# A change to a kernel

A Trainium2 kernel in raw Bass. Each change is traced through the code before it is run; then its result is given, and at the end why.

## The kernel

This version passes the check below. Parts that the changes do not touch are left out, as marked.

~~~python
from contextlib import ExitStack
import concourse.bass as bass
from concourse import mybir
F32 = mybir.dt.float32
BF16 = mybir.dt.bfloat16
I32 = mybir.dt.int32
F16 = mybir.dt.float16
ALU = mybir.AluOpType
ACT = mybir.ActivationFunctionType
P = 128
EPS = 1e-5
def gnn(nc, x, src, dst, W1, b1, W2, b2, We1, be1, We2, be2, Wn1, bn1, Wn2, bn2, out):
    N, D = x.shape
    E = src.shape[0]
    EP = 125
    ET = E // EP
    assert EP * ET == E and D == P
    B = 4
    GN = B * P
    G = -(-N // GN)
    NP = G * GN
    LASTP = (N - (G - 1) * GN) // B
    assert LASTP * B == N - (G - 1) * GN and G % 2 == 0
    TRASH = N
    with ExitStack() as ctx:
        def sb(name, shape, dt=F32):
            return ctx.enter_context(nc.sbuf_tensor(name, shape, dt))
        def ps(name, shape, dt=F32):
            return ctx.enter_context(nc.psum_tensor(name, shape, dt))
        def own(name):
            return ctx.enter_context(nc.semaphore(name))
        def table(name, cols=D):
            return nc.dram_tensor(name, [NP, cols], F32, kind="Internal").ap()
# ... lines 34 to 36 left out
        norm_tab = nc.dram_tensor("norm_tab", [P * G * B, 1], F32, kind="Internal").ap()
        deg_tab = nc.dram_tensor("deg_tab", [G * B, P], F32, kind="Internal").ap()
        SLOTS = P
        early = sb("early", [P, G, 2, D])
        early_flat = early[:, :, :, :].rearrange("p g h d -> p (g h d)")
        taken = [0]
        def within(cols, dt=F32):
            taken[0] += cols
            part = early_flat[:, taken[0] - cols:taken[0]]
            return part if dt == F32 else part.bitcast(dt)
# ... lines 47 to 60 left out
        deg_out = sb("deg_out", [P, G * B])
        deg_in = sb("deg_in", [P, G * B])
        nsrc = sb("nsrc", [P, G * B])
# ... lines 64 to 97 left out
        pA = [ps(f"pA{k}", [P, 512]) for k in range(2)]
# ... lines 99 to 104 left out
        def sem(name):
            return ctx_sem.enter_context(nc.semaphore(name))
# ... lines 107 to 121 left out
        ctx_sem.close()
        def tiles(eng, body):
            body(0)
            with eng.Fori(1, ET) as t:
                body(t)
        def wait(eng, semaphore, value):
            if not (isinstance(value, int) and value <= 0):
                eng.wait_ge(semaphore, value)
        def groups(eng, body):
            body(0, 0, 0)
            body(1, 1, 0)
            with eng.Fori(1, G // 2 - 1) as i:
                body(2 * i, 0, i)
                body(2 * i + 1, 1, i)
            body(G - 2, 0, G // 2 - 1)
            body(G - 1, 1, G // 2 - 1)
        def rows_of(t, g):
            return t.rearrange("(g p i) d -> g p i d", p=P, i=B)[bass.ds(g, 1)].rearrange("g p i d -> (g p) i d")
        SLOTS = P
        HN = GN // 2
        T = 2 * G
        WIN = HN + SLOTS
        CS = 100
        CW = WIN + CS
        CL = (E - CW) // CS + 1
        KEY = 1 << 16
        win_tab = [nc.dram_tensor(f"win_tab{k}", [CL + 1, CW], I32, kind="Internal").ap() for k in range(2)]
        vpart_tab = nc.dram_tensor("vpart_tab", [6, D], BF16, kind="Internal").ap()
        deg16_tab = nc.dram_tensor("deg16_tab", [G * B, P], BF16, kind="Internal").ap()
        regular_i = sb("regular_i", [1, 4], I32)
        upper = sb("upper", [P, P])
        edge_f, loop, rank = code[0:2], code[2], code[3]
        off1 = sb("off1", [P, 1])
        check = sb("check", [P, 8])
        verdict = sb("verdict", [1, 8])
        tile_first = sb("tile_first", [P, 2, G])
        below = sb("below", [EP, 5, 2, G], BF16)
        onesb = sb("onesb", [P, P], BF16)
        first_win = sb("first_win", [P, 2])
        first_i = sb("first_i", [P, 2], I32)
        my_first = sb("my_first", [P, 2])
        taken[0] = 0
        def halved(t):
            return t.rearrange("p (h w) -> p h w", h=2)
        win_i = [halved(within(2 * CW, I32)) for k in range(2)]
        win_f = [halved(within(2 * CW)) for k in range(2)]
        wa, wb = halved(within(2 * CW)), halved(within(2 * CW))
        taken[0] = 0
        keys = sb("keys", [P, 2, SLOTS])
        kT = sb("kT", [P, 2, G], I32)
        t0 = sb("t0", [P, 2, G], I32); t1 = sb("t1", [P, 2, G], I32); t2 = sb("t2", [P, 2, G], I32)
        sidx = sb("sidx", [P, 2, G], I32)
        didx = sb("didx", [P, 2, G], I32)
        nidx = sb("nidx", [P, 2, G], I32)
# ... lines 176 to 182 left out
        def rows4(k):
            return late[:, k, :].rearrange("p (i d) -> p i d", i=B)
# ... lines 185 to 203 left out
        fo = go + [rows4(4), rows4(5)]
        fst = [sb(f"fst{r}", [P, B, 6]) for r in range(4)]
        fmv = [sb(f"fmv{r}", [P, B, 2]) for r in range(4)]
        fsd = [sb(f"fsd{r}", [P, B]) for r in range(4)]
        frs = [sb(f"frs{r}", [P, B]) for r in range(4)]
        fnm = [sb(f"fnm{r}", [P, B]) for r in range(4)]
        ranked = own("ranked"); rank_off = own("rank_off"); win_built = own("win_built"); below_set = own("below_set")
        counted = own("counted"); first_set = own("first_set"); win_in = own("win_in"); checked = own("checked"); check_sum = own("check_sum")
        verdict_set = own("verdict_set")
        keys_set = own("keys_set"); keys_turned = own("keys_turned"); slots_set = own("slots_set")
        f_hot = own("f_hot"); f_hist = own("f_hist"); f_hp = own("f_hp"); f_in = own("f_in"); f_recip = own("f_recip"); f_norm = own("f_norm")
        f_degt = own("f_degt"); f_deg16 = own("f_deg16"); f_tabs = own("f_tabs"); f_fuse_pe = own("f_fuse_pe"); f_fuse = own("f_fuse"); f_parts = own("f_parts"); f_parts_in = own("f_parts_in")
        f_clean = own("f_clean"); norm_saved = own("norm_saved"); early_in = own("early_in")
        class Phase:
            def __init__(self, s):
                def four(name):
                    return [own(f"{name}_{s}_{r}") for r in range(4)]
                self.x_in = four("rows_of_group")
                self.x2_in = four("x_of_group") if s == 1 else None
                self.d_in = four("degrees_of_group") if s == 2 else None
                self.gathered = four("gathered")
                self.stored = four("stored")
                self.col_set = own(f"col_set_{s}")
                self.hot_set = own(f"hot_set_{s}")
                self.summed = own(f"summed_{s}")
                self.evacuated = own(f"evacuated_{s}")
                self.mixed = own(f"mixed_{s}")
                self.scaled_msg = own(f"scaled_msg_{s}") if s == 0 else None
                self.scaled = own(f"scaled_{s}")
                self.rsum = own(f"rsum_{s}")
                self.radd = own(f"radd_{s}")
                self.hid = own(f"hid_{s}")
                self.hidact = own(f"hidact_{s}")
                self.outp = own(f"outp_{s}")
                self.posted = own(f"posted_{s}")
                self.rooted = own(f"rooted_{s}")
                self.recip = own(f"recip_{s}")
                self.inverted = own(f"inverted_{s}")
                self.result = own(f"result_{s}")
        phases = [Phase(s) for s in range(3)]
        LOADS = 2 + 8 + 2 + 4 + 2
        def v3(t):
            return t.rearrange("p (i d) -> p i d", i=B)
        class At:
            def __init__(self, g, r, u):
                self.g, self.r, self.u = g, r, u
                self.b = r % 2
        def pipeline(eng, body, lead, lag, peel=1):
            def fixed(j):
                def at(d):
                    g = j + d
                    return At(g, g % 4, g // 4) if 0 <= g < G else None
                return at
            def turning(i, jm):
                def at(d):
                    k = jm + d
                    return At(4 * i + k, k % 4, i + k // 4)
                return at
            for j in range(-lead, 4 * peel):
                body(fixed(j))
            turns = (G - lead) // 4
            with eng.Fori(peel, turns) as i:
                for jm in range(4):
                    body(turning(i, jm))
            for j in range(4 * turns, G + lag):
                body(fixed(j))
        def after(eng, semaphore, at, back=0):
            wait(eng, semaphore, at.g + (1 - back))
        def landed(eng, semaphore, at, dmas=1, back=0):
            wait(eng, semaphore[at.r], at.u * (16 * dmas) + 16 * dmas * (1 - back))
        def tables_complete(eng, s):
            for r in range(4):
                eng.wait_ge(phases[s].stored[r], 16 * len(range(r, G, 4)))
        def slow_sync(sp):
            sp.wait_ge(zero_set, 1)
            nz = 0
# ... lines 280 to 285 left out
            sp.wait_ge(norm_ready, 2)
            sp.dma_start(norm_tab.rearrange("(p c) o -> p (c o)", p=P), nsrc[:, :]).then_inc(tabs_saved, 16)
            sp.wait_ge(deg_saved, 4)
            for c in range(4):
# ... lines 290 to 295 left out
                def load(g, b, u, s=s):
                    wait(sp, group_out[b], s * (G // 2) + u)
                    sp.dma_start(ga[b][:, :, :], rows_of(agg_tab[s], g)).then_inc(a_in[s][b], 16)
                    if s == 1:
                        if isinstance(g, int) and g == G - 1:
                            sp.dma_start(gx[b][0:LASTP, :, :], x[(G - 1) * GN:N, :].rearrange("(p i) d -> p i d", i=B)).then_inc(x_in[s][b], 16)
                        else:
                            sp.dma_start(gx[b][:, :, :], x[bass.ds(g * GN, GN), :].rearrange("(p i) d -> p i d", i=B)).then_inc(x_in[s][b], 16)
                    if s == 2:
                        sp.dma_start(gx[b][:, :, :], rows_of(x1_tab, g)).then_inc(x_in[s][b], 16)
                        sp.dma_start(gd[b][:, :], deg_tab.rearrange("(g i) p -> g (i p)", i=B)[bass.ds(g, 1), :]).then_inc(d_in[b], 16)
                groups(sp, load)
        def slow_pool(pool):
            nc.gpsimd.memset(zero[:, :], 0.0).then_inc(zero_set, 1)
            pool.wait_ge(zeroed, 16 * 42)
            pool.wait_ge(tabs_saved, 16 * 5)
            feat = [x, hs_tab, x1_tab]
            for s in range(3):
# ... lines 314 to 316 left out
                def edges(t, s=s):
                    nc.gpsimd.tensor_copy(col[:, 0:1], src_i[:, bass.ds(t, 1)])
                    nc.gpsimd.tensor_copy(col[:, 1:2], dst_i[:, bass.ds(t, 1)])
                    nc.gpsimd.tensor_copy(col[:, 2:3], nidx_i[:, bass.ds(t, 1)]).then_inc(col_ready, 1)
                    pool.wait_ge(col_ready, t + 1 + s * ET)
                    pool.sem_inc(held, 1)
                    nc.gpsimd.indirect_dma_start(out=rows[:, 0, :], out_offset=None, in_=feat[s][:, :],
                                                 in_offset=bass.IndirectOffsetOnAxis(ap=col[:, 0:1], axis=0)).then_inc(rows_in, 16)
                    if s == 0:
                        nc.gpsimd.indirect_dma_start(out=nrow[:, :], out_offset=None, in_=norm_tab[:, :],
                                                     in_offset=bass.IndirectOffsetOnAxis(ap=col[:, 2:3], axis=0)).then_inc(nrow_in, 16)
                    if s == 2:
                        nc.gpsimd.indirect_dma_start(out=rows[:, 1, :], out_offset=None, in_=feat[s][:, :],
                                                     in_offset=bass.IndirectOffsetOnAxis(ap=col[:, 1:2], axis=0)).then_inc(rows2_in, 16)
                    pool.wait_ge(scat_ready, t + 1 + s * ET)
                    pool.wait_ge(comb_ready, t + 1 + s * ET)
                    pool.sem_inc(held, 1)
                    nc.gpsimd.indirect_dma_start(out=agg_tab[s][:, :], out_offset=bass.IndirectOffsetOnAxis(ap=scat_i[:, 0:1], axis=0),
                                                 in_=comb[:, :], in_offset=None, compute_op=ALU.add).then_inc(scattered, 16)
                    pool.wait_ge(scattered, 16 * t + (16 + s * ET * 16))
                tiles(pool, edges)
        def slow_vector(dve, n, step):
# ... lines 339 to 345 left out
            step(nc.vector.tensor_copy(dst_f[:, :], dst_i[:, :]))
            def hots(b, t, u):
                wait(dve, hist_done, u)
                for k in range(2):
                    nc.vector.tensor_scalar(hot[b][0:EP, k, :], iota_c[0:EP, 0:P], code[2 * k][:, bass.ds(t, 1)], None, ALU.is_equal)
                    last = nc.vector.tensor_scalar(hotc[b][0:EP, k, :], iota_c[0:EP, :], code[2 * k + 1][:, bass.ds(t, 1)], None, ALU.is_equal)
                last.then_inc(hot_ready, 1)
# ... lines 353 to 376 left out
            for s in range(3):
                def edges(t, s=s, n0=n[0]):
# ... lines 379 to 383 left out
                    dve.wait_ge(dst_spread, t + 1 + s * ET)
                    nc.vector.tensor_scalar(same[:, :], pA[0][0:EP, 0:EP], cnt[:, 2:3], None, ALU.is_equal).then_inc(same_ready, 1)
                    dve.wait_ge(same_ready, t + 1 + s * ET)
                    nc.vector.tensor_tensor_reduce(out=junk[:, :], in0=same[:, :], in1=lower[0:EP, 0:EP], scale=1.0, scalar=0.0,
# ... lines 388 to 408 left out
                def bc(v, g):
                    return v[:, bass.ds(g * B, B)].rearrange("p (i o) -> p i o", o=1).to_broadcast([P, B, D])
                def bd(v):
                    return v[:, :].rearrange("p (o d) -> p o d", o=1).to_broadcast([P, B, D])
# ... lines 413 to 416 left out
                    def link(ins):
                        c[0] += 1
                        ins.then_inc(chain, 1)
                        dve.wait_ge(chain, g * per + (base + c[0]))
                    def v3(t):
                        return t.rearrange("p (i d) -> p i d", i=B)
# ... lines 423 to 455 left out
        def slow_scalar(act):
            act.wait_ge(fuse_dve, 1)
            nc.scalar.activation(nsrc[:, :], nsrc[:, :], ACT.Sqrt).then_inc(norm_ready, 1)
            nc.scalar.activation(ndst[:, :], ndst[:, :], ACT.Sqrt).then_inc(norm_ready, 1)
            for s in range(3):
# ... lines 461 to 463 left out
                    def edges(t):
                        act.wait_ge(edge_turned, t + 1)
                        nc.scalar.copy(edT[:, :, :], pB[0][:, 0:2 * EP].rearrange("p (k e) -> p k e", k=2)).then_inc(edge_copied, 1)
                    tiles(act, edges)
                def pre(g, b, u, s=s):
                    act.wait_ge(turned, s * G + g + 1)
                    nc.scalar.copy(aT[b][:, :], pA[b][:, :]).then_inc(copied, 1)
                    if s == 2:
                        nc.scalar.copy(xT[b][:, :], pC[b][:, :]).then_inc(copied, 1)
# ... lines 473 to 487 left out
        def slow_tensor(pe):
            def hist(b, t, i, start=False, stop=False):
                pe.wait_ge(hot_ready, t + 1)
                for k in range(2):
                    last = nc.tensor.matmul(pA[k][:, 0:G * B], hot[b][0:EP, k, :], hotc[b][0:EP, k, :], start=start, stop=stop)
                return last
            hist(0, 0, 0, start=True)
            hist(1, 1, 0).then_inc(hist_done, 1)
            with pe.Fori(1, ET // 2 - 1) as i:
                hist(0, 2 * i, i)
                hist(1, 2 * i + 1, i).then_inc(hist_done, 1)
            hist(0, ET - 2, 0)
            hist(1, ET - 1, 0, stop=True).then_inc(hist_done, 1)
            pe.wait_ge(fuse_dve, 1)
            for c in range(4):
# ... lines 503 to 511 left out
            for s in range(3):
                def edges(t, s=s):
                    pe.wait_ge(dst_spread, t + 1 + s * ET)
                    nc.tensor.transpose(pA[0][0:EP, 0:EP], dstB[:, :], ident[0:EP, 0:EP]).then_inc(dst_turned, 1)
                    if s == 2:
                        pe.wait_ge(rows_in, 16 * t + (16 + s * ET * 16))
# ... lines 518 to 522 left out
                        nc.tensor.matmul(pC[0][0:EP, 0:D], edT[:, 0, :], we1a[:, :], start=True, stop=False)
                        nc.tensor.matmul(pC[0][0:EP, 0:D], edT[:, 1, :], we1b[:, :], start=False, stop=True).then_inc(edge_mlp, 1)
                    pe.wait_ge(same_ready, t + 1 + s * ET)
                    if s == 1:
# ... lines 527 to 533 left out
                def mm(g, b, u, s=s):
# ... lines 535 to 549 left out
                    else:
                        pe.wait_ge(copied, 2 * g + (2 * G + 2))
                        nc.tensor.matmul(pB[b][:, :], wn1a[:, :], xT[b][:, :], start=True, stop=False)
                        nc.tensor.matmul(pB[b][:, :], wf[:, :], aT[b][:, :], start=False, stop=False)
                        pe.wait_ge(d_in[b], 16 * u + 16)
                        nc.tensor.matmul(pB[b][:, :], vrow[:, :], gd[b][:, :], start=False, stop=True).then_inc(mult, 1)
                        pe.wait_ge(hidden, g + 1)
                        for i in range(B):
                            last = nc.tensor.matmul(pD[b][:, i * P:(i + 1) * P], mT[b][:, i * P:(i + 1) * P], wn2[:, :], start=True, stop=True)
                        last.then_inc(mult2, 1)
                groups(pe, mm)
        def fast_sync(sp):
            sp.wait_ge(f_norm, 2)
            sp.dma_start(norm_tab.rearrange("(p c) o -> p (c o)", p=P), nsrc[:, :]).then_inc(norm_saved, 16)
            for s in range(3):
                ph = phases[s]
                if s:
                    tables_complete(sp, s - 1)
                if s == 1:
                    sp.wait_ge(f_deg16, 4)
                    for c in range(4):
                        m = min(P, G * B - c * P)
                        sp.dma_start(deg16_tab[c * P:c * P + m, :], degT16[0:m, c, :]).then_inc(f_tabs, 16)
                    sp.wait_ge(f_parts, 1)
                    sp.dma_start(vpart_tab.rearrange("(o k) d -> o k d", o=1), vparts[:, :, :]).then_inc(f_parts_in, 16)
                    sp.wait_ge(f_parts_in, 16)
                    sp.dma_start(vp3[:, :, :], vpart_tab.rearrange("(k v) d -> k v d", v=2)).then_inc(f_parts_in, 16)
                if s == 2:
                    sp.wait_ge(f_tabs, 16 * 4)
                lag = 6
                def load(g, rows, table, arrived):
                    if table is x and isinstance(g.g, int) and g.g == G - 1:
                        sp.dma_start(rows[g.r][0:LASTP, :, :], x[(G - 1) * GN:N, :].rearrange("(p i) d -> p i d", i=B)).then_inc(arrived[g.r], 16)
                    else:
                        sp.dma_start(rows[g.r][:, :, :], table[bass.ds(g.g * GN, GN), :].rearrange("(p i) d -> p i d", i=B)).then_inc(arrived[g.r], 16)
                def body(at, s=s, ph=ph, lag=lag, load=load):
                    g = at(0)
                    if g:
                        if s == 0:
                            after(sp, ph.hot_set, g, 4)
                        elif s == 1:
                            after(sp, ph.summed, g, 4)
                        else:
                            after(sp, ph.posted, g, 4)
                            after(sp, ph.hid, g, 4)
                        sp.sem_inc(held, 1)
                        load(g, fx, (x, hs_tab, x1_tab)[s], ph.x_in)
                        if s == 2:
                            sp.dma_start(fd[g.r][:, :], deg16_tab.rearrange("(g i) p -> g (i p)", i=B)[bass.ds(g.g, 1), :].to_broadcast([3, GN])).then_inc(ph.d_in[g.r], 16)
                    if s == 1 and at(-1):
                        after(sp, ph.posted, at(-1), 4)
                        sp.sem_inc(held, 1)
                        load(at(-1), fx2, x, ph.x2_in)
                    g = at(-lag)
                    if g:
                        after(sp, ph.result, g)
                        sp.sem_inc(held, 1)
                        if s < 2:
                            sp.dma_start((hs_tab, x1_tab)[s][bass.ds(g.g * GN, GN), :].rearrange("(p i) d -> p i d", i=B), fo[g.r][:, :, :]).then_inc(ph.stored[g.r], 16)
                        elif isinstance(g.g, int) and g.g == G - 1:
                            sp.dma_start(out[(G - 1) * GN:N, :].rearrange("(p i) d -> p i d", i=B), fo[g.r][0:LASTP, :, :]).then_inc(ph.stored[g.r], 16)
                        else:
                            sp.dma_start(out[bass.ds(g.g * GN, GN), :].rearrange("(p i) d -> p i d", i=B), fo[g.r][:, :, :]).then_inc(ph.stored[g.r], 16)
                pipeline(sp, body, 0, lag, 2)
            tables_complete(sp, 2)
        def fast_pool(pool):
            for r in range(4):
                nc.gpsimd.memset(fr[r][:, :, :], 0.0).then_inc(f_clean, 1)
                nc.gpsimd.memset(fn[r][:, :], 0.0).then_inc(f_clean, 1)
            nc.gpsimd.memset(early_flat[:, 12 * CW:], 0.0).then_inc(f_clean, 1)
            pool.wait_ge(f_clean, 9)
            pool.wait_ge(slots_set, 1)
            for g in range(G):
                for h in range(2):
                    nc.gpsimd.indirect_dma_start(out=early[:, g, h, :], out_offset=None, in_=x[:, :],
                                                 in_offset=bass.IndirectOffsetOnAxis(ap=sidx[:, h, g:g + 1], axis=0),
                                                 bounds_check=N - 1, oob_is_err=False).then_inc(early_in, 16)
            pool.wait_ge(norm_saved, 16)
            for s in range(3):
                ph = phases[s]
                if s:
                    tables_complete(pool, s - 1)
                n_rows = 4 if s == 2 else 2
                def body(at, s=s, ph=ph, n_rows=n_rows):
                    g = at(1)
                    if g:
                        landed(pool, ph.gathered, g, n_rows, 1)
                        last = nc.gpsimd.tensor_copy(fcol[g.r][:, 0:2], (sidx if s else nidx)[:, :, bass.ds(g.g, 1)].rearrange("p h o -> p (h o)"))
                        if s == 2:
                            last = nc.gpsimd.tensor_copy(fcol[g.r][:, 2:4], didx[:, :, bass.ds(g.g, 1)].rearrange("p h o -> p (h o)"))
                        last.then_inc(ph.col_set, 1)
                    g = at(0)
                    if g:
                        after(pool, ph.col_set, g)
                        after(pool, ph.summed, g, 4)
                        pool.sem_inc(held, 1)
                        for k in range(n_rows):
                            if s == 0:
                                dest, tab, bound = fn[g.r][:, k:k + 1], norm_tab, P * G * B - 1
                            else:
                                dest, tab, bound = fr[g.r][:, k, :], (None, hs_tab, x1_tab)[s], N - 1
                            nc.gpsimd.indirect_dma_start(out=dest, out_offset=None, in_=tab[:, :],
                                                         in_offset=bass.IndirectOffsetOnAxis(ap=fcol[g.r][:, k:k + 1], axis=0),
                                                         bounds_check=bound, oob_is_err=False).then_inc(ph.gathered[g.r], 16)
                pipeline(pool, body, 1, 0)
        def fast_vector(dve, n):
            def step(ins):
                n[0] += 1
                ins.then_inc(chain, 1)
                dve.wait_ge(chain, n[0])
            for k in range(SLOTS // 8):
                for h in range(2):
                    last = nc.vector.max(keys[0:G, h, 8 * k:8 * k + 8], wa[0:G, h, :])
                step(last)
                if k < SLOTS // 8 - 1:
                    for h in range(2):
                        last = nc.vector.match_replace(wa[0:G, h, :], keys[0:G, h, 8 * k:8 * k + 8], wa[0:G, h, :], -1.0)
                    step(last)
            dve.sem_inc(keys_set, 1)
            dve.wait_ge(keys_turned, 1)
            step(nc.vector.tensor_copy(kT[:, :, :], pA[0][:, 0:T].rearrange("p (h g) -> p h g", h=2)))
            def bits(dest, of, a, b, opa, opb=None):
                step(nc.vector.tensor_scalar(dest[:, :, :], of[:, :, :], a, b, opa, opb) if opb is not None
                     else nc.vector.tensor_scalar(dest[:, :, :], of[:, :, :], a, None, opa))
            SHR, SHL, AND = ALU.logical_shift_right, ALU.logical_shift_left, ALU.bitwise_and
# ... lines 675 to 684 left out
            bits(t1, sidx, 9, 2, SHR, SHL)
            bits(t2, sidx, 3, None, AND)
            step(nc.vector.tensor_tensor(scol[:, :, :], t1[:, :, :], t2[:, :, :], ALU.add))
            step(nc.vector.scalar_tensor_tensor(nidx[:, :, :], srow[:, :, :], float(G * B), scol[:, :, :], ALU.mult, ALU.add))
            dve.sem_inc(slots_set, 1)
            def hots(t, k):
                wait(dve, f_hist, t - 3)
                of = bass.ds(t, 1)
                nc.vector.tensor_scalar(hot[k % 2][:, k // 2, :], iota_b[:, 0:P], srow[:, :, :].rearrange("p h g -> p (h g)")[:, of], None, ALU.is_equal)
                nc.vector.tensor_scalar(hotc[k % 2][:, k // 2, :], iota_c[:, :], scol[:, :, :].rearrange("p h g -> p (h g)")[:, of], None, ALU.is_equal).then_inc(f_hot, 1)
            def places(h):
                step(nc.vector.tensor_tensor(hp[:, :, :], iota_b[:, 0:64].rearrange("p (o q) -> p o q", o=1).to_broadcast([P, G, 64]),
                                             dq[:, h, :].rearrange("p (g o) -> p g o", o=1).to_broadcast([P, G, 64]), ALU.is_equal))
                nc.vector.tensor_tensor(hi[:, :, :], iota_b[:, 0:B].rearrange("p (o q) -> p o q", o=1).to_broadcast([P, G, B]),
                                        di[:, h, :].rearrange("p (g o) -> p g o", o=1).to_broadcast([P, G, B]), ALU.is_equal).then_inc(f_hp, 1)
            dve.wait_ge(f_clean, 9)
            places(0)
            for k in range(4):
                hots(k, k)
            dve.wait_ge(f_in, 1)
            places(1)
            with dve.Fori(1, T // 4) as i:
                for k in range(4):
                    hots(4 * i + k, k)
            dve.wait_ge(f_hist, T)
            dve.wait_ge(f_in, 2)
            step(nc.vector.tensor_scalar(deg_out[:, :], pA[1][:, 0:G * B], 1.0, None, ALU.add))
            step(nc.vector.tensor_scalar(deg_in[:, :], pD[0][:, 0:G * B], 1.0, None, ALU.add))
            nc.vector.reciprocal(nsrc[:, :], deg_out[:, :])
            nc.vector.reciprocal(ndst[:, :], deg_in[:, :]).then_inc(f_recip, 1)
            dve.wait_ge(f_degt, 1)
            for c in range(4):
                m = min(P, G * B - c * P)
                nc.vector.tensor_copy(degT16[0:m, c, :], pB[0][0:m, c * P:(c + 1) * P]).then_inc(f_deg16, 1)
            dve.wait_ge(f_fuse_pe, 1)
            nc.vector.tensor_copy(we2T[:, :], pB[1][:, 0:D])
            nc.vector.tensor_tensor(wes[:, :], we1a[:, :], we1b[:, :], ALU.add).then_inc(f_fuse, 1)
            dve.wait_ge(f_fuse_pe, 2)
            nc.vector.tensor_copy(wf[:, :], pB[1][:, 128:128 + D])
            step(nc.vector.tensor_copy(vrow[:, :], pB[1][0:1, 256:256 + D]))
            for v, row in enumerate((vrow, be1r)):
# ... lines 726 to 730 left out
            dve.sem_inc(f_parts, 1)
            dve.wait_ge(f_norm, 2)
            def per_group(v, g):
                return v[:, bass.ds(g.g * B, B)].rearrange("p (i o) -> p i o", o=1).to_broadcast([P, B, D])
            def bias(v):
                return v[:, :].rearrange("p (o d) -> p o d", o=1).to_broadcast([P, B, D])
            for s in range(3):
# ... lines 738 to 742 left out
                def hot_rows(g, s=s, ph=ph):
                    after(dve, ph.summed if s < 2 else ph.rsum, g, 2)
                    if s == 0:
                        dve.wait_ge(ph.x_in[g.r], 16 * g.u + 16)
                        nc.vector.tensor_tensor(v3(mT[g.b][:, :]), fx[g.r][:, :, :], per_group(nsrc, g), ALU.mult)
                    for h in range(2):
                        c = dcode[:, h, bass.ds(g.g, 1)]
                        last = nc.vector.tensor_scalar(fhot[g.b][:, h, :], iota_b[:, :], c, None, ALU.is_equal)
                    last.then_inc(ph.hot_set, 1)
                def link(g, k, ins, per=per, base=base):
                    ins.then_inc(chain, 1)
                    dve.wait_ge(chain, g.g * per + (base + k))
                def post(g, s=s, ph=ph, link=link):
                    if s == 0:
                        after(dve, ph.scaled, g)
                        link(g, 1, nc.vector.tensor_tensor(z[g.b][:, :, :], z[g.b][:, :, :], bias(b1b), ALU.add))
                        wait(dve, ph.stored[g.r], 16 * g.u)
                        nc.vector.scalar_tensor_tensor(fo[g.r][:, :, :], z[g.b][:, :, :], 0.0, per_group(nsrc, g), ALU.max, ALU.mult).then_inc(ph.result, 1)
                        return
                    if s == 1:
# ... lines 763 to 779 left out
                def invert(g, ph=ph):
                    after(dve, ph.rooted, g)
                    nc.vector.reciprocal(frs[g.r][:, :], fsd[g.r][:, :]).then_inc(ph.recip, 1)
                    after(dve, ph.recip, g)
                    nc.vector.scalar_tensor_tensor(fnm[g.r][:, :], fmv[g.r][:, :, 0], -1.0, frs[g.r][:, :], ALU.mult, ALU.mult).then_inc(ph.inverted, 1)
                def body(at, s=s, ph=ph):
                    if s == 2 and at(0):
                        g = at(0)
                        after(dve, ph.rsum, g)
                        after(dve, ph.scaled, g)
                        after(dve, ph.hid, g, 2)
                        nc.vector.tensor_tensor(aT[g.b][:, :], pC[0][:, :], fs[g.b][:, :], ALU.add).then_inc(ph.radd, 1)
                    if at(3 if s < 2 else 2):
                        hot_rows(at(3 if s < 2 else 2))
                    if at(0 if s < 2 else -1):
                        post(at(0 if s < 2 else -1))
                    if s and at(-1 if s < 2 else -2):
                        invert(at(-1 if s < 2 else -2))
                pipeline(dve, body, 3 if s < 2 else 2, (0, 1, 2)[s])
                n[0] += per * G
        def fast_scalar(act):
            act.wait_ge(f_recip, 1)
            nc.scalar.activation(nsrc[:, :], nsrc[:, :], ACT.Sqrt).then_inc(f_norm, 1)
            nc.scalar.activation(ndst[:, :], ndst[:, :], ACT.Sqrt).then_inc(f_norm, 1)
            act.wait_ge(f_norm, 2)
            act.wait_ge(loaded, 16 * LOADS)
            act.wait_ge(early_in, 16 * T)
            for s in range(3):
                ph = phases[s]
                if s:
                    tables_complete(act, s - 1)
                def normalise(g, ph=ph):
                    after(act, ph.inverted, g)
                    wait(act, ph.stored[g.r], 16 * g.u)
                    for i in range(B):
                        last = nc.scalar.activation(fo[g.r][:, i, :], fy[g.r][:, i, :], ACT.Identity,
                                                    scale=frs[g.r][:, i:i + 1], bias=fnm[g.r][:, i:i + 1])
                    last.then_inc(ph.result, 1)
                def root(g, ph=ph):
                    after(act, ph.posted, g)
                    nc.scalar.activation(fsd[g.r][:, :], fmv[g.r][:, :, 1], ACT.Sqrt, bias=eps[:, 0:1]).then_inc(ph.rooted, 1)
                def evacuate(g, s=s, ph=ph):
                    after(act, ph.summed, g)
                    if s < 2:
                        after(act, ph.mixed, g, 2)
                        nc.scalar.copy(aT[g.b][:, :], pA[g.b][:, :]).then_inc(ph.evacuated, 1)
                    else:
                        after(act, ph.hid, g, 2)
                        nc.scalar.copy(xT[g.b][:, :], pA[0][:, :])
                        nc.scalar.copy(fe[g.b][:, :], pA[1][:, :]).then_inc(ph.evacuated, 1)
                def messages(g, ph=ph):
                    landed(act, ph.gathered, g, 2)
                    after(act, ph.summed, g, 2)
                    for h in range(2):
                        last = nc.scalar.activation(fm[g.b][:, h, :], early[:, bass.ds(g.g, 1), h, :].rearrange("p o d -> p (o d)"),
                                                    ACT.Identity, scale=fn[g.r][:, h:h + 1])
                    last.then_inc(ph.scaled_msg, 1)
                def body(at, s=s, ph=ph, root=root, normalise=normalise, evacuate=evacuate, messages=messages):
                    if s < 2:
                        g = at(0)
                        if g:
                            after(act, ph.mixed, g)
                            after(act, ph.result if s == 0 else ph.posted, g, 2)
                            for i in range(B):
                                last = nc.scalar.activation(z[g.b][:, i, :], pB[g.b][:, i * D:(i + 1) * D], ACT.Identity,
                                                            scale=ndst[:, bass.ds(g.g * B + i, 1)])
                            last.then_inc(ph.scaled, 1)
                        if at(2):
                            evacuate(at(2))
                        if s == 0 and at(3):
                            messages(at(3))
                        if s == 1 and at(-1):
                            root(at(-1))
                        if s == 1 and at(-2):
                            normalise(at(-2))
                        return
                    if at(1):
                        evacuate(at(1))
                    if at(-2):
                        root(at(-2))
                    if at(-3):
                        normalise(at(-3))
                    g = at(1)
                    if g:
                        after(act, ph.mixed, g)
                        after(act, ph.rsum, g, 2)
                        nc.scalar.activation(fm[g.b][:, :, :], pB[1][:, 0:2 * D].rearrange("p (h d) -> p h d", h=2), ACT.Relu)
                        after(act, ph.radd, g, 2)
                        nc.scalar.activation(fs[g.b][:, :], pB[0][:, :], ACT.Relu, bias=be1c[:, 0:1]).then_inc(ph.scaled, 1)
                    g = at(0)
                    if g:
                        after(act, ph.hid, g)
                        after(act, ph.outp, g, 2)
                        nc.scalar.activation(mT[g.b][:, :], pC[1][:, :], ACT.Relu, bias=bn1c[:, 0:1]).then_inc(ph.hidact, 1)
                pipeline(act, body, (3, 2, 1)[s], (0, 2, 3)[s])
        def fast_tensor(pe):
            pe.wait_ge(keys_set, 1)
            for h in range(2):
                last = nc.tensor.transpose(pA[0][:, h * G:(h + 1) * G], keys[0:G, h, :], ident[0:G, 0:G])
            last.then_inc(keys_turned, 1)
            def hist(t, k, start=False, stop=False):
                pe.wait_ge(f_hot, t + 1)
                nc.tensor.matmul(pA[1][:, 0:G * B], hot[k % 2][:, k // 2, :], hotc[k % 2][:, k // 2, :], start=start, stop=stop).then_inc(f_hist, 1)
            def degrees_in(h):
                pe.wait_ge(f_hp, h + 1)
                for g in range(G):
                    last = nc.tensor.matmul(pD[0][64 * h:64 * h + 64, B * g:B * g + B], hp[:, g, :], hi[:, g, :], start=True, stop=True)
                last.then_inc(f_in, 1)
            degrees_in(0)
            for k in range(4):
                hist(k, k, start=k == 0)
            degrees_in(1)
            with pe.Fori(1, T // 4 - 1) as i:
                for k in range(4):
                    hist(4 * i + k, k)
            for k in range(4):
                hist(T - 4 + k, k, stop=k == 3)
            pe.wait_ge(f_recip, 1)
            for c in range(4):
                m = min(P, G * B - c * P)
                last = nc.tensor.transpose(pB[0][0:m, c * P:(c + 1) * P], deg_in[:, c * P:c * P + m], ident[:, :])
            last.then_inc(f_degt, 1)
            nc.tensor.transpose(pB[1][:, 0:D], we2[:, :], ident[:, :]).then_inc(f_fuse_pe, 1)
            pe.wait_ge(f_fuse, 1)
            nc.tensor.matmul(pB[1][:, 128:128 + D], we2T[:, :], wn1b[:, :], start=True, stop=True)
            nc.tensor.matmul(pB[1][0:1, 256:256 + D], be2c[:, :], wn1b[:, :], start=True, stop=True).then_inc(f_fuse_pe, 1)
            def halves(t, h):
                return t[:, :].rearrange("p (i h q) -> p h i q", i=B, h=2)[:, h]
            for s in range(3):
                ph = phases[s]
# ... lines 910 to 914 left out
                if s == 2:
                    pe.wait_ge(f_parts_in, 32)
                def sums(dest, rows, g, first):
                    for h in range(2):
                        last = nc.tensor.matmul(halves(dest, h), rows[:, h, :], fhot[g.b][:, h, :].rearrange("p (i q) -> p i q", i=B),
                                                start=first and h == 0, stop=h == 1, skip_group_check=True)
                    return last
                def stage_a(g, s=s, ph=ph, sums=sums):
                    if s < 2:
# ... lines 924 to 930 left out
                        for i in range(B):
                            nc.tensor.matmul(pA[g.b][:, i * P:(i + 1) * P], (v3(mT[g.b][:, :]) if s == 0 else fx[g.r])[:, i, :], ident[:, :],
                                             start=i == 0, stop=False, is_transpose=True, skip_group_check=True)
                        sums(pA[g.b], fr[g.r] if s else fm[g.b], g, False).then_inc(ph.summed, 1)
                        return
                    pe.wait_ge(ph.x_in[g.r], 16 * g.u + 16)
# ... lines 937 to 942 left out
                def stage_b(g, s=s, ph=ph):
# ... lines 944 to 958 left out
                    last.then_inc(ph.mixed, 1)
                def body(at, s=s, ph=ph, stage_a=stage_a, stage_b=stage_b, sums=sums):
                    if s < 2:
                        if at(0):
                            stage_b(at(0))
                        if at(2):
                            stage_a(at(2))
                        return
                    if at(1):
                        stage_a(at(1))
                    g = at(0)
                    if g:
                        after(pe, ph.hot_set, g)
                        after(pe, ph.scaled, g)
                        after(pe, ph.radd, g, 1)
                        sums(pC[0], fm[g.b], g, True).then_inc(ph.rsum, 1)
                    g = at(-1)
                    if g:
                        after(pe, ph.hidact, g)
                        after(pe, ph.posted, g, 2)
                        for i in range(B):
                            last = nc.tensor.matmul(pD[g.b][:, i * P:(i + 1) * P], mT[g.b][:, i * P:(i + 1) * P], wn2[:, :], start=True, stop=True)
                        last.then_inc(ph.outp, 1)
                    if at(1):
                        stage_b(at(1))
                    g = at(0)
                    if g:
                        nc.tensor.matmul(pC[1][:, :], wn1a[:, :], xT[g.b][:, :], start=True, stop=False)
                        after(pe, ph.radd, g)
                        nc.tensor.matmul(pC[1][:, :], wf[:, :], aT[g.b][:, :], start=False, stop=False)
                        pe.wait_ge(ph.d_in[g.r], 16 * g.u + 16)
                        nc.tensor.matmul(pC[1][:, :], vp3[:, 0, :], fd[g.r][:, :], start=False, stop=True).then_inc(ph.hid, 1)
                pipeline(pe, body, 2 if s < 2 else 1, 1 if s == 2 else 0)
        block = ctx.enter_context(nc.Block())
# ... lines 993 to 1014 left out
        def _(pool):
            nc.gpsimd.memset(ones[:, :], 1.0).then_inc(consts, 1)
            nc.gpsimd.memset(eps[:, :], EPS).then_inc(consts, 1)
            nc.gpsimd.iota(iota_c[:, :], [[1, G * B]], base=0, channel_multiplier=0, allow_small_or_imprecise_dtypes=True).then_inc(consts, 1)
            nc.gpsimd.iota(iota_p[:, :], [[0, 1]], base=0, channel_multiplier=1, allow_small_or_imprecise_dtypes=True).then_inc(consts, 1)
            nc.gpsimd.iota(trash[:, :], [[0, 1]], base=TRASH, channel_multiplier=1, allow_small_or_imprecise_dtypes=True).then_inc(consts, 1)
            pool.wait_ge(consts, 5)
            nc.gpsimd.affine_select(out=ident[:, :], in_=ones[:, :], compare_op=ALU.is_equal, fill=0.0,
# ... lines 1023 to 1025 left out
            nc.gpsimd.affine_select(out=upper[:, :], in_=ones[:, :], compare_op=ALU.is_gt, fill=0.0,
                                    base=0, pattern=[[1, P]], channel_multiplier=-1).then_inc(consts, 1)
            nc.gpsimd.memset(onesb[:, :], 1.0).then_inc(consts, 1)
            nc.gpsimd.memset(check[:, :], 0.0).then_inc(consts, 1)
            nc.gpsimd.iota(tile_first[:, :, :], [[HN, 2], [GN, G]], base=0, channel_multiplier=0, allow_small_or_imprecise_dtypes=True).then_inc(consts, 1)
            nc.gpsimd.iota(my_first[:, :], [[HN, 2]], base=0, channel_multiplier=GN, allow_small_or_imprecise_dtypes=True).then_inc(consts, 1)
            nc.gpsimd.iota(iota_b[:, :], [[1, HN]], base=0, channel_multiplier=0, allow_small_or_imprecise_dtypes=True).then_inc(consts, 1)
            pool.wait_ge(first_set, 1)
            pool.wait_ge(win_built, 64)
            for k in range(2):
                for h in range(2):
                    nc.gpsimd.indirect_dma_start(out=win_i[k][0:G, h, :], out_offset=None, in_=win_tab[k][:, :],
                                                 in_offset=bass.IndirectOffsetOnAxis(ap=first_i[0:G, h:h + 1], axis=0)).then_inc(win_in, 16)
            pool.wait_ge(verdict_set, 1)
            regular = pool.value_load(regular_i[0:1, 0:1], min_val=0, max_val=1)
# ... lines 1041 to 1045 left out
        def _(dve):
            n = [0]
            def step(ins):
                n[0] += 1
                ins.then_inc(chain, 1)
                dve.wait_ge(chain, n[0])
# ... lines 1052 to 1065 left out
            step(nc.vector.tensor_scalar(first_win[0:G, :], pD[1][0:G, 0:2], -1.0, 0.0, ALU.add, ALU.max))
            nc.vector.tensor_scalar(first_i[0:G, :], first_win[0:G, :], float(CL), None, ALU.min).then_inc(first_set, 1)
            dve.wait_ge(rank_off, 1)
            step(nc.vector.tensor_scalar(off1[0:EP, :], pD[0][0:EP, 0:1], -1.0, None, ALU.add))
# ... lines 1070 to 1093 left out
            step(last)
            nc.vector.tensor_reduce(regular_i[:, 0:1], verdict[:, 0:4], mybir.AxisListType.X, ALU.min).then_inc(verdict_set, 1)
            dve.wait_ge(verdict_set, 1)
            regular = dve.value_load(regular_i[0:1, 0:1], min_val=0, max_val=1)
# ... lines 1098 to 1102 left out
        def _(act):
            for k, v in enumerate((src, dst)):
                act.dma_start(win_tab[k][0:CL, :], bass.AP(v.tensor, v.offset, [[CS, CL], [1, CW]])).then_inc(win_built, 16)
                act.dma_start(win_tab[k][CL:CL + 1, :], v[E - CW:E].rearrange("(o n) -> o n", o=1)).then_inc(win_built, 16)
            act.wait_ge(verdict_set, 1)
            regular = act.value_load(regular_i[0:1, 0:1], min_val=0, max_val=1)
            with act.If(regular == 1):
                fast_scalar(act)
            with act.Else():
                slow_scalar(act)
# ... lines 1113 to 1130 left out
_INS = ['x', 'src', 'dst', 'L0_gnn_W1', 'L0_gnn_b1', 'L0_gnn_W2', 'L0_gnn_b2', 'L1_gnn_We1', 'L1_gnn_be1', 'L1_gnn_We2',
        'L1_gnn_be2', 'L1_gnn_Wn1', 'L1_gnn_bn1', 'L1_gnn_Wn2', 'L1_gnn_bn2']
def kernel(**inputs):
# ... lines 1134 to 1139 left out
    for name in _INS:
        a = _np.ascontiguousarray(inputs[name])
        arrays[f"in_{name}_dram"] = a
        args.append(nc.dram_tensor(f"in_{name}_dram", a.shape, _mybir.dt.from_np(a.dtype), kind="ExternalInput").ap())
    args.append(nc.dram_tensor("out_0_dram", args[0].shape, F32, kind="ExternalOutput").ap())
# ... lines 1145 to 1148 left out
~~~

## The check

Each version is built for the chip and then run in the instruction-level simulator with its race detector on. The run must end, and the outputs must be finite and agree with the reference within bounds. A version can fail by a data race, a semaphore race, a deadlock, NaN or inf, wrong values, a read of memory that it has not written, or a refusal by the build. The simulator fills memory that was never written with NaN and refuses most reads of bytes that still belong to an earlier tile.

## Change 1, to the kernel above

~~~diff
--- before.py
+++ after.py
@@ -160,6 +160,7 @@
         first_win = sb("first_win", [P, 2])
         first_i = sb("first_i", [P, 2], I32)
         my_first = sb("my_first", [P, 2])
+        EARLY, LATER = 60, 80
         taken[0] = 0
         def halved(t):
             return t.rearrange("p (h w) -> p h w", h=2)
@@ -213,7 +214,7 @@
         keys_set = own("keys_set"); keys_turned = own("keys_turned"); slots_set = own("slots_set")
         f_hot = own("f_hot"); f_hist = own("f_hist"); f_hp = own("f_hp"); f_in = own("f_in"); f_recip = own("f_recip"); f_norm = own("f_norm")
         f_degt = own("f_degt"); f_deg16 = own("f_deg16"); f_tabs = own("f_tabs"); f_fuse_pe = own("f_fuse_pe"); f_fuse = own("f_fuse"); f_parts = own("f_parts"); f_parts_in = own("f_parts_in")
-        f_clean = own("f_clean"); norm_saved = own("norm_saved"); early_in = own("early_in")
+        f_clean = own("f_clean"); norm_saved = own("norm_saved"); early_in = own("early_in"); late_in = [own(f"late_in{k}") for k in range(2)]
         class Phase:
             def __init__(self, s):
                 def four(name):
@@ -248,7 +249,7 @@
             def __init__(self, g, r, u):
                 self.g, self.r, self.u = g, r, u
                 self.b = r % 2
-        def pipeline(eng, body, lead, lag, peel=1):
+        def pipeline(eng, body, lead, lag, peel=1, breaks=()):
             def fixed(j):
                 def at(d):
                     g = j + d
@@ -262,9 +263,15 @@
             for j in range(-lead, 4 * peel):
                 body(fixed(j))
             turns = (G - lead) // 4
-            with eng.Fori(peel, turns) as i:
-                for jm in range(4):
-                    body(turning(i, jm))
+            start = peel
+            for turn, action in (*breaks, (turns, None)):
+                if start < turn:
+                    with eng.Fori(start, turn) as i:
+                        for jm in range(4):
+                            body(turning(i, jm))
+                start = turn
+                if action:
+                    action()
             for j in range(4 * turns, G + lag):
                 body(fixed(j))
         def after(eng, semaphore, at, back=0):
@@ -559,7 +566,7 @@
                         last.then_inc(mult2, 1)
                 groups(pe, mm)
         def fast_sync(sp):
-            sp.wait_ge(f_norm, 2)
+            sp.wait_ge(f_norm, 1)
             sp.dma_start(norm_tab.rearrange("(p c) o -> p (c o)", p=P), nsrc[:, :]).then_inc(norm_saved, 16)
             for s in range(3):
                 ph = phases[s]
@@ -572,9 +579,9 @@
                         sp.dma_start(deg16_tab[c * P:c * P + m, :], degT16[0:m, c, :]).then_inc(f_tabs, 16)
                     sp.wait_ge(f_parts, 1)
                     sp.dma_start(vpart_tab.rearrange("(o k) d -> o k d", o=1), vparts[:, :, :]).then_inc(f_parts_in, 16)
+                if s == 2:
                     sp.wait_ge(f_parts_in, 16)
                     sp.dma_start(vp3[:, :, :], vpart_tab.rearrange("(k v) d -> k v d", v=2)).then_inc(f_parts_in, 16)
-                if s == 2:
                     sp.wait_ge(f_tabs, 16 * 4)
                 lag = 6
                 def load(g, rows, table, arrived):
@@ -619,11 +626,13 @@
             nc.gpsimd.memset(early_flat[:, 12 * CW:], 0.0).then_inc(f_clean, 1)
             pool.wait_ge(f_clean, 9)
             pool.wait_ge(slots_set, 1)
-            for g in range(G):
-                for h in range(2):
-                    nc.gpsimd.indirect_dma_start(out=early[:, g, h, :], out_offset=None, in_=x[:, :],
-                                                 in_offset=bass.IndirectOffsetOnAxis(ap=sidx[:, h, g:g + 1], axis=0),
-                                                 bounds_check=N - 1, oob_is_err=False).then_inc(early_in, 16)
+            def x_of_sources(groups, arrived):
+                for g in groups:
+                    for h in range(2):
+                        nc.gpsimd.indirect_dma_start(out=early[:, g, h, :], out_offset=None, in_=x[:, :],
+                                                     in_offset=bass.IndirectOffsetOnAxis(ap=sidx[:, h, g:g + 1], axis=0),
+                                                     bounds_check=N - 1, oob_is_err=False).then_inc(arrived, 16)
+            x_of_sources(range(EARLY), early_in)
             pool.wait_ge(norm_saved, 16)
             for s in range(3):
                 ph = phases[s]
@@ -651,7 +660,10 @@
                             nc.gpsimd.indirect_dma_start(out=dest, out_offset=None, in_=tab[:, :],
                                                          in_offset=bass.IndirectOffsetOnAxis(ap=fcol[g.r][:, k:k + 1], axis=0),
                                                          bounds_check=bound, oob_is_err=False).then_inc(ph.gathered[g.r], 16)
-                pipeline(pool, body, 1, 0)
+                def late_rows(k):
+                    first = EARLY + 2 * (k - 1)
+                    x_of_sources(range(first, first + 2), late_in[0 if first < LATER else 1])
+                pipeline(pool, body, 1, 0, 1, [(k, lambda k=k: late_rows(k)) for k in range(1, 1 + (G - EARLY) // 2)] if s == 0 else ())
         def fast_vector(dve, n):
             def step(ins):
                 n[0] += 1
@@ -703,14 +715,14 @@
                 hots(k, k)
             dve.wait_ge(f_in, 1)
             places(1)
-            with dve.Fori(1, T // 4) as i:
-                for k in range(4):
-                    hots(4 * i + k, k)
+            with dve.Fori(0, (T - 4) // 8) as i:
+                for k in range(8):
+                    hots(8 * i + (4 + k), k % 4)
             dve.wait_ge(f_hist, T)
+            step(nc.vector.tensor_scalar(deg_out[:, :], pA[1][:, 0:G * B], 1.0, None, ALU.add))
+            nc.vector.reciprocal(nsrc[:, :], deg_out[:, :]).then_inc(f_recip, 1)
             dve.wait_ge(f_in, 2)
-            step(nc.vector.tensor_scalar(deg_out[:, :], pA[1][:, 0:G * B], 1.0, None, ALU.add))
             step(nc.vector.tensor_scalar(deg_in[:, :], pD[0][:, 0:G * B], 1.0, None, ALU.add))
-            nc.vector.reciprocal(nsrc[:, :], deg_out[:, :])
             nc.vector.reciprocal(ndst[:, :], deg_in[:, :]).then_inc(f_recip, 1)
             dve.wait_ge(f_degt, 1)
             for c in range(4):
@@ -800,10 +812,11 @@
         def fast_scalar(act):
             act.wait_ge(f_recip, 1)
             nc.scalar.activation(nsrc[:, :], nsrc[:, :], ACT.Sqrt).then_inc(f_norm, 1)
+            act.wait_ge(f_recip, 2)
             nc.scalar.activation(ndst[:, :], ndst[:, :], ACT.Sqrt).then_inc(f_norm, 1)
             act.wait_ge(f_norm, 2)
             act.wait_ge(loaded, 16 * LOADS)
-            act.wait_ge(early_in, 16 * T)
+            act.wait_ge(early_in, 16 * 2 * EARLY)
             for s in range(3):
                 ph = phases[s]
                 if s:
@@ -871,7 +884,9 @@
                         after(act, ph.hid, g)
                         after(act, ph.outp, g, 2)
                         nc.scalar.activation(mT[g.b][:, :], pC[1][:, :], ACT.Relu, bias=bn1c[:, 0:1]).then_inc(ph.hidact, 1)
-                pipeline(act, body, (3, 2, 1)[s], (0, 2, 3)[s])
+                pipeline(act, body, (3, 2, 1)[s], (0, 2, 3)[s], 1,
+                         [((EARLY - 3) // 4, lambda: act.wait_ge(late_in[0], 16 * 2 * (LATER - EARLY))),
+                          ((LATER - 3) // 4, lambda: act.wait_ge(late_in[1], 16 * 2 * (G - LATER)))] if s == 0 else ())
         def fast_tensor(pe):
             pe.wait_ge(keys_set, 1)
             for h in range(2):
@@ -889,12 +904,12 @@
             for k in range(4):
                 hist(k, k, start=k == 0)
             degrees_in(1)
-            with pe.Fori(1, T // 4 - 1) as i:
-                for k in range(4):
-                    hist(4 * i + k, k)
-            for k in range(4):
-                hist(T - 4 + k, k, stop=k == 3)
-            pe.wait_ge(f_recip, 1)
+            with pe.Fori(0, (T - 4) // 8 - 1) as i:
+                for k in range(8):
+                    hist(8 * i + (4 + k), k % 4)
+            for k in range(8):
+                hist(T - 8 + k, k % 4, stop=k == 7)
+            pe.wait_ge(f_recip, 2)
             for c in range(4):
                 m = min(P, G * B - c * P)
                 last = nc.tensor.transpose(pB[0][0:m, c * P:(c + 1) * P], deg_in[:, c * P:c * P + m], ident[:, :])
~~~

### Trace

1. The hunks in order.
   - Constants `EARLY, LATER = 60, 80`.
   - New semaphores `late_in[0..1]`.
   - `pipeline` takes `breaks` and splits its `Fori`.
   - `fast_sync` waits `f_norm` 1 instead of 2 before the `norm_tab` store.
   - The `vp3` load moves from s==1 to s==2 (`f_parts_in`).
   - `fast_pool` gathers 60 groups of `early` first, the rest between turns of phase 0.
   - `fast_vector`: the histogram loop is unrolled by 8; the `deg_out`/`nsrc` work moves ahead of `f_in` 2; `f_recip` now counts to 2.
   - `fast_scalar`: second `f_recip` wait, `early_in` target 16*2*60, and two breaks.
   - `fast_tensor`: histogram unroll by 8, `f_recip` 2.

2. Sizes. The shapes are not printed. `for c in range(4)` with `m = min(P, G * B - c * P)` needs G*B in 385..512, so G is even in 98..128. `zeroed, 16 * 42` over three tables gives 14 pieces per table, and 98 = 14*7. The constants are consistent with G = 98, T = 196; this value is inferred and used below.

3. Histogram on the Vector side. The four prologue tiles are t = 0..3. The loop is `Fori(0, 192 // 8 = 24)` with t = 8i+4+k: first trip 4..11, trip 12 gives 100..107, last trip 188..195. All 196 tiles appear once. The buffer number k%4 equals t%4, since 8i+4 is a multiple of 4. The wait is `f_hist >= t - 3`: at t = 4 it is 1, so tile 0, the last user of that buffer, has finished. At t = 195 it is 192, which covers tile 191. Buffer reuse keeps its distance.

4. Histogram on the Tensor side. `Fori(0, 23)` runs t = 4..187, then `T - 8 + k` gives 188..195 with `stop=k == 7` at 195. Each waits `f_hot >= t + 1`. Each tile increments `f_hist` once, 196 in all, which meets `wait_ge(f_hist, T)`. Does the two-buffer-pair index match the Vector side? k%4 is used on both, so yes.

5. Moved degree work. After `f_hist` = T the Vector engine reads `pA[1]`. The Tensor engine has issued both `degrees_in` before the later tiles and then stands at `f_recip` 2, so nothing writes `pA[1]` at that time. The Trainium skill's PSUM page says matmuls start and complete in program order, so a finished last tile means the bank is quiet. `deg_out` goes through `step` before the reciprocal reads it. `deg_in` still waits `f_in` 2 and goes through `step`. Two steps before, two after, so `n[0]` and the later `chain` bases are unchanged.

6. Does an intermediate `f_recip` or `f_norm` value become ambiguous? `f_recip` 1 is the `nsrc` reciprocal, 2 the `ndst` reciprocal, both on one in-order engine. The Scalar engine takes the root of `nsrc` after 1 and of `ndst` after 2. `f_norm` 1 is therefore the `nsrc` root alone, because the second activation stands behind the first on the same in-order engine. The sync store reads only `nsrc`, so `wait_ge(f_norm, 1)` covers its data. The Vector engine and Scalar engine still wait `f_norm` 2 before using both. The Tensor engine's `deg_in` transposes wait 2, after the `deg_in` step. Every reader of the split pair is covered.

7. `vp3`. At s==1 the `vparts` store is issued and reaches `f_parts_in` 16. At s==2, after `tables_complete(sp, 1)`, the queue waits 16 and then issues the load, which brings 32. The Tensor engine waits `f_parts_in` 32 at the start of s==2, before the printed read `vp3[:, 0, :]`. Could this be circular? `tables_complete(sp, 1)` depends on phase 1 stores, which no printed line ties to `vp3`; the sync queue issues the load before its phase 2 group loads. No cycle. The removed wait at s==1 protected only the DRAM read that moved with it. Whether `vparts` or `vp3` share bytes with another buffer is in unprinted declarations.

8. Pool breaks. They are k = 1..19 with peel 1 and turns (98-1)//4 = 24. k=1: `start < turn` is 1<1, no loop, then groups 60, 61. k=2: `Fori(1, 2)`, then 62, 63. k=10: groups 78, 79. k=19: after turn 18, groups 96, 97. Finally `Fori(19, 24)`, and the fixed epilogue from j = 96. Turns 1..23 each run once. The lambda binds `k=k`.

9. Counts. `late_in[0]` gets k = 1..10: 20 groups, 40 transfers, 640; the wait is 16*2*20 = 640. `late_in[1]` gets k = 11..19: 18 groups, 36 transfers, 576; the wait is 16*2*18 = 576. `early_in` gets 120 transfers, 1920; the wait is 16*2*60 = 1920. Each wait is for the full total, so partial engine counts of several transfers in flight cannot satisfy one too early.

10. Does the Scalar engine read a late group before its wait? Lead is 3. Fixed bodies j = -3..3 read `early` groups 0..6. Turn i reads 4i+3..4i+6. The first break is (60-3)//4 = 14: turn 13 ends at 58, the wait stands before turn 14, which reads 59..62. The second is (80-3)//4 = 19: turn 18 ends at 78, turn 19 reads 79..82. Turns end at (98-3)//4 = 23, and the epilogue reads 95..97. All after the matching wait.

11. Could these waits deadlock? Before turn 14 the Scalar engine needs pool breaks up to 10, thus pool turns 1..9, groups up to 39 with `after(pool, ph.summed, g, 4)` = 36. Messages up to 58 are allowed by then. Before turn 19 it needs pool turns to 18, groups up to 75, `summed` >= 72, and `col_set` for 76, an increment of the pool's own. Scalar has offered messages up to 78, so groups up to 71 are summed without it passing the break. The mix and scale chain of older groups also lies before the break. The cycle does not form.

12. Bytes of `early`. Windows occupy 12*CW = 12*484 = 5808 columns, so groups 0..22; late groups start at column 60*256 = 15360, in the area that the pool memset, with `f_clean` 9 waited before any gather. Skipped out-of-bounds rows therefore hold zeros. In phase 0 the Scalar engine reads other groups' columns. `sidx` has no printed writer after `slots_set`. Could another buffer alias the late columns in phase 0? Earlier all gathers ran from `slots_set` on; any sharing would need an unprinted declaration.

13. Semaphore budget. Printed `own` calls come to 29 shared plus 93 for the phases; two more give 124, beside unprinted ones. `ctx_sem.close()` returns the slow-path ones. The limit is not visibly reached. The added transfers are DRAM to SBUF gathers of the same form, legal on the pool queue.

14. Weighing. No printed line yields a fault. The riskiest new access is the Scalar read of groups 60 and up in `early` while later gathers run; it is closed by `act.wait_ge(late_in[0], 16 * 2 * (LATER - EARLY))` before turn 14 and its twin before turn 19. Remaining doubt lies in G and in hidden buffer sharing. The forecast is that the version passes.

Verdict before the run: it passes the check (chance of passing: 88 in 100).

### Result

The version passed the check.

## Why change 1 passed

A near version deadlocked:

~~~text
DeadlockException: Deadlock detected!
simulate(): machine quiescent with 6 timeline(s) still parked — deadlock:
  Core 0: ACT waits for PL, PL waits for PE, PE waits for ACT.
  The program has branches, so an instruction said to be still to come may never run.
  Core 0: ACT is stuck at I-5532 (RegisterMove, just after kernel.py:843): late_in (Sem189) is 960 and must be >= 1088. PL I-2310 (DMACopy, kernel.py:631) would add 16, but comes 8 instructions after I-2299, where PL is stuck; 7 more instructions would add to it.
[cut]
~~~

From that version to this one (the hunks that bear on the fault; 4 others are left out):

~~~diff
--- before.py
+++ after.py
@@ -161,5 +161,5 @@
         first_i = sb("first_i", [P, 2], I32)
         my_first = sb("my_first", [P, 2])
-        EARLY = 64
+        EARLY, LATER = 60, 80
         taken[0] = 0
         def halved(t):
@@ -215,5 +215,5 @@
         f_hot = own("f_hot"); f_hist = own("f_hist"); f_hp = own("f_hp"); f_in = own("f_in"); f_recip = own("f_recip"); f_norm = own("f_norm")
         f_degt = own("f_degt"); f_deg16 = own("f_deg16"); f_tabs = own("f_tabs"); f_fuse_pe = own("f_fuse_pe"); f_fuse = own("f_fuse"); f_parts = own("f_parts"); f_parts_in = own("f_parts_in")
-        f_clean = own("f_clean"); norm_saved = own("norm_saved"); early_in = own("early_in"); late_in = own("late_in")
+        f_clean = own("f_clean"); norm_saved = own("norm_saved"); early_in = own("early_in"); late_in = [own(f"late_in{k}") for k in range(2)]
         class Phase:
             def __init__(self, s):
@@ -266,7 +266,8 @@
             start = peel
             for turn, action in (*breaks, (turns, None)):
-                with eng.Fori(start, turn) as i:
-                    for jm in range(4):
-                        body(turning(i, jm))
+                if start < turn:
+                    with eng.Fori(start, turn) as i:
+                        for jm in range(4):
+                            body(turning(i, jm))
                 start = turn
                 if action:
@@ -660,6 +661,8 @@
                                                          in_offset=bass.IndirectOffsetOnAxis(ap=fcol[g.r][:, k:k + 1], axis=0),
                                                          bounds_check=bound, oob_is_err=False).then_inc(ph.gathered[g.r], 16)
-                pipeline(pool, body, 1, 0, 1, [(k, lambda k=k: x_of_sources(range(EARLY + 2 * (k - 2), min(G, EARLY + 2 * (k - 1))), late_in))
-                                               for k in range(2, 2 + (G - EARLY + 1) // 2)] if s == 0 else ())
+                def late_rows(k):
+                    first = EARLY + 2 * (k - 1)
+                    x_of_sources(range(first, first + 2), late_in[0 if first < LATER else 1])
+                pipeline(pool, body, 1, 0, 1, [(k, lambda k=k: late_rows(k)) for k in range(1, 1 + (G - EARLY) // 2)] if s == 0 else ())
         def fast_vector(dve, n):
             def step(ins):
@@ -882,5 +886,6 @@
                         nc.scalar.activation(mT[g.b][:, :], pC[1][:, :], ACT.Relu, bias=bn1c[:, 0:1]).then_inc(ph.hidact, 1)
                 pipeline(act, body, (3, 2, 1)[s], (0, 2, 3)[s], 1,
-                         [((EARLY - 3) // 4, lambda: act.wait_ge(late_in, 16 * 2 * (G - EARLY)))] if s == 0 else ())
+                         [((EARLY - 3) // 4, lambda: act.wait_ge(late_in[0], 16 * 2 * (LATER - EARLY))),
+                          ((LATER - 3) // 4, lambda: act.wait_ge(late_in[1], 16 * 2 * (G - LATER)))] if s == 0 else ())
         def fast_tensor(pe):
             pe.wait_ge(keys_set, 1)
~~~

The likeliest place to break was a circular wait in phase 0. The Scalar engine waits for late `early` rows, which the Pool queue issues only between its own turns, and those turns wait on `ph.summed`.

The near version waited for every late row before Scalar turn (64-3)//4 = 15, after messages up to group 62. Its target was 16\*2\*(98-64) = 1088. Breaks k = 2..16 supplied 30 groups, 960. Break 17 follows Pool turn 16, whose group 67 needs `summed` >= 64, so group 63 must be summed. Its message lay behind the Scalar wait. The missing 128 are the 8 transfers of breaks 17 and 18, as the message shows: one DMACopy and 7 more.

Now `late_in[0]` asks 640 before turn 14. Break 10 completes that after Pool turn 9, where group 39 needs `summed` >= 36. `late_in[1]` asks 576 before turn 19. Break 19 follows Pool turn 18, where group 75 needs 72, while Scalar's messages through 78 stand before its wait. Splitting at `LATER` keeps both waits satisfiable. `if start < turn` skips the empty loop that the break at k = 1 would otherwise give.

The rule, that a wait must not precede work its own increments depend on, comes from the code and the message.

The trace in hindsight. The forecast was right. Step 11 decided it, with steps 8 to 10 supplying the schedule and the counts: 40 transfers for 640, 36 for 576, 120 for 1920. Step 2 inferred G = 98 partly from a guess about `zeroed, 16 * 42`; the near message's 1088 confirms it. Step 13 rested on left-out lines for the remaining semaphores and for what `ctx_sem.close()` returns; the build's success settles that nothing ran out. Steps 7 and 12 left buffer sharing in unprinted declarations open; the pass settles this for the simulator only. The chip was not run.

To carry over. When gathers are moved between the turns of a pipeline and a consumer waits for them in bulk, find the producer turn that issues the last awaited gather and check that its back-pressure wait needs only work the consumer did before its own wait.
